# A change to a kernel

A Trainium2 kernel in raw Bass for eight cores. Each change is traced through the code before it is run; then its result is given, and at the end why.

## The inputs

From the reference program:

~~~python
kernel_name = 'mk_prb_d1_jaxref_1024_5dbbf7'
~~~

The reference program's inputs, by name, type and shape, before any split over the cores:

~~~text
L0_attn_x: float32 [32, 2048, 1024]
L0_attn_w_in: float32 [3072, 1024]
L0_attn_w_out: float32 [1024, 1024]
L0_ffn_weight_q: int8 [1024, 1024]
L0_ffn_weight_scale: float32 [1024]
L0_ffn_bias: float32 [1024]
~~~

## The kernel

This version passes the check below. Parts that the changes do not touch are left out, as marked.

~~~python
import numpy as np
import ml_dtypes
import concourse.bass as bass
import concourse.mybir as mybir
from concourse.bass_utils import run_bass_kernel_spmd
from contextlib import ExitStack
F32 = mybir.dt.float32
BF16 = mybir.dt.bfloat16
I8 = mybir.dt.int8
U32 = mybir.dt.uint32
ALU = mybir.AluOpType
AF = mybir.ActivationFunctionType
AX = mybir.AxisListType.X
BF = ml_dtypes.bfloat16
H = 16
E = 1024
TOK = 512
NCORES = 8
SEQ = 2048
SLOPES = [2.0 ** (-(h + 1) * 8.0 / H) for h in range(H)]
MAGIC = 12582912.0
SCALE = 0.125
NE = 7
CENTER = 32.0
NPB = 5
PAIR2 = 3
NXR = 3
ENGS = ("sync", "tensor", "vector", "scalar", "gpsimd")
SEM_OF = {"tensor": "T", "vector": "V", "scalar": "S", "gpsimd": "G"}
TILES = [4, 0, 1, 2, 3]
STEPS = 5
SLOTS = 8
PV_BEAT = {0: 4, 1: 4, 2: 5, 3: 5, 4: 6}
PV_BEAT_ODD = {0: 4, 1: 4, 2: 5, 3: 5, 4: 5}
PER_BLOCK = STEPS * SLOTS
PLAN = [
# ... lines 37 to 46 left out
    [("V", 0, 1), ("V", 0, 2), ("V", 0, 3), None, None],
    [("K", 2, 0), ("Q", 2, 0), ("V", 1, 0), None, None],
    [("K", 3, 0), ("Q", 3, 0), ("V", 1, 1), None, None],
    [("K", 4, 0), ("Q", 4, 0), ("V", 1, 2), None, None],
    [("V", 1, 3), ("K", 5, 0), ("Q", 5, 0), None, None],
    [("K", 6, 0), ("Q", 6, 0), None, None, None],
    [("K", 7, 0), ("Q", 7, 0), None, None, None],
    PLAN[7],
]
XN_LOAD = {(0, 0): 0, (1, 0): 1, (2, 0): 2, (3, 0): 3}
XN_STAT = {(1, 1): 0, (2, 1): 1, (3, 1): 2, (4, 1): 3}
XN_NORM = {(1, 2): 0, (2, 2): 1, (3, 2): 2, (4, 2): 3}
XN_AMAX = {(1, 4): 0, (2, 4): 1, (3, 4): 2, (4, 4): 3}
XN_TURN_DMA = (5, 4)
XN_SCALES = (5, 0)
XR_LOAD_OWN = {(5, 0): 0, (7, 0): 1, (7, 3): 2}
XQ_MAKE_OWN = {(7, 1): 0}
XQ_TURN_OWN = {(7, 3): 0}
XR_LOAD = {(3, 3): 3}
XQ_MAKE = {(0, 2): 1, (1, 3): 2, (4, 2): 3}
XB_MAKE = {(0, 1): 0, (2, 3): 1, (4, 3): 2, (5, 2): 3}
XQ_TURN = {(0, 4): 1, (3, 2): 2, (4, 4): 3}
FROWS_AT = (2, 0)
LAST_SLOT = [("FO", 0, 0), ("FO", 0, 1), ("FO", 1, 0), ("FO", 1, 1), ("FO", 2, 0)]
END_PLAN = {(0, 0): ("F", 2, 1), (0, 2): ("F", 3, 0), (0, 3): ("F", 3, 1), (0, 4): ("P", 0, 0),
            (1, 0): ("P", 0, 1), (1, 1): ("P", 1, 0), (1, 2): ("P", 1, 1), (1, 3): ("P", 2, 0),
            (1, 4): ("P", 2, 1), (2, 0): ("P", 3, 0), (2, 1): ("P", 3, 1)}
LAST_LOAD = {(0, 1): 0, (0, 2): 1, (5, 0): 2, (6, 3): 3}
LAST_MAKE = {(4, 4): 0, (5, 3): 1, (6, 4): 2, (7, 2): 3}
LAST_TURN = {(5, 2): 0, (6, 3): 1, (7, 2): 2, (7, 4): 3}
LAST_BIAS = {(5, 2): 0, (6, 1): 1, (7, 1): 2}
END_BIAS = (0, 0)
FIRST_NORM = {(1, 0): 0, (1, 1): 1, (1, 2): 2, (1, 3): 3}
FIRST_TURN = {(1, 4): 0, (2, 0): 1, (2, 1): 2, (2, 2): 3}
FIRST_WEIGHTS = {(2, 4): (8, 9, 10, 11, 12, 13, 14, 15)}
FIRST_MEAN = {(2, 0): 0, (2, 1): 1, (2, 2): 2, (2, 3): 3}
FIRST_AMAX = {(0, 1): 0, (0, 2): 1, (0, 3): 2, (0, 4): 3}
FIRST_SCALES = (1, 0)
SECOND_LOAD = {(0, 3): 0, (0, 4): 1, (2, 3): 2, (3, 0): 3}
SECOND_STAT = {(1, 4): 0, (2, 1): 1, (3, 3): 2, (4, 1): 3}
SECOND_NORM = {(2, 0): 0, (2, 2): 1, (3, 4): 2, (4, 2): 3}
SECOND_AMAX = {(2, 2): 0, (2, 4): 1, (4, 0): 2, (4, 4): 3}
def _split3(x):
    out = []
    rest = np.asarray(x, np.float64)
    for _ in range(3):
        part = rest.astype(np.float32).astype(BF)
        out.append(part)
        rest = rest - part.astype(np.float64)
    return out
def _host_constants():
    c = {}
    c["ident"] = np.eye(128, dtype=BF)
    jj = np.arange(128)[None, :]
    pp = np.arange(128)[:, None]
    tri = np.zeros((128, 256), BF)
    tri[:, 0:128] = np.where(jj > pp, 0.0, 1.0).astype(BF)
    tri[:, 128:256] = np.where(jj < pp, 0.0, 1.0).astype(BF)
    c["tri"] = tri
    pos = np.arange(512, dtype=np.float64)
    er = np.zeros((2, NE, 2, PAIR2, 512), BF)
    for h in range(2 * PAIR2):
        s8 = 8.0 * SLOPES[h]
        keys = _split3(-s8 * (pos + CENTER + 256.0))
        for slot in range(2):
            sign = 1.0 if slot == 0 else -1.0
            off = _split3(np.full(512, sign * s8 * 256.0))
            rows = [np.full(512, s8).astype(BF)] + keys + off
            for r in range(NE):
                er[h % 2, r, slot, h // 2] = rows[r]
    c["erows"] = er.reshape(2, NE, 2 * PAIR2 * 512)
    kb = np.zeros((128, H - 2 * PAIR2, 8), np.float32)
# ... lines 119 to 125 left out
    for v, (qrow, sign) in enumerate([(np.zeros(512, BF), 1.0), (q, -1.0), (q, 1.0)]):
        rows = [qrow] + [one] * 3 + [(one * BF(sign)).astype(BF)] * 3
        for r in range(NE):
            fr[v, r, :] = rows[r][None, :]
    c["frows"] = fr.reshape(3, NE, 1024)
    return c
class Prog:
    def __init__(self, sem_names):
        self.ops = {e: [] for e in ENGS}
        self.cnt = {s: 0 for s in sem_names}
    def op(self, eng, fn, waits=(), inc=True):
        sem = SEM_OF[eng] if inc else None
        self.ops[eng].append((fn, list(waits), sem, 1))
        if sem is None:
            return None
        self.cnt[sem] += 1
        return (sem, self.cnt[sem])
    def dma(self, eng, dst, src, sem, waits=()):
        self.ops[eng].append((lambda e, d=dst, s=src: e.dma_start(out=d, in_=s), list(waits), sem, 16))
        self.cnt[sem] += 16
        return (sem, self.cnt[sem])
    def turn(self, dst, src, sem, waits=()):
        self.ops["sync"].append((lambda e, d=dst, s=src: e.dma_start_transpose(d, s), list(waits), sem, 16))
        self.cnt[sem] += 16
        return (sem, self.cnt[sem])
    def emit(self, block, sems):
        for eng_name in ENGS:
            ops_list = self.ops[eng_name]
            deco = {"sync": block.sync, "tensor": block.tensor, "vector": block.vector,
                    "scalar": block.scalar, "gpsimd": block.gpsimd}[eng_name]
            def body(eng, ops_list=ops_list):
                seen = {}
                for fn, waits, sem, amt in ops_list:
                    for (s, v) in waits:
                        if v > seen.get(s, 0):
                            eng.wait_ge(sems[s], v)
                            seen[s] = v
                    inst = fn(eng)
                    if sem is not None:
                        inst.then_inc(sems[sem], amt)
            deco(body)
def build_nc(n_seq=4, n_blk=4):
    nc = bass.Bass("TRN2", target_bir_lowering=False)
    NT = n_seq * n_blk
    def dram(name, shape, dt, kind="ExternalInput"):
        return nc.dram_tensor(name, shape, dt, kind=kind).ap()
    xh = dram("x", [NT * TOK, E], F32)
    outh = dram("out", [NT * TOK, E], F32, "ExternalOutput")
    w2h = dram("w2", [16, 128, 1024], F32)
    wvh = dram("wv", [2, 128, 4096], F32)
# ... lines 176 to 185 left out
    with ExitStack() as ctx:
        def sb(name, shape, dt):
            return ctx.enter_context(nc.sbuf_tensor(name, shape, dt))
        wv_sb = sb("wv_sb", [128, 2 * 8 * 512], BF16)
        wout_sb = sb("wout_sb", [128, 8 * 1024], BF16)
        wq_sb = sb("wq_sb", [128, 8 * 1024], BF16)
# ... lines 192 to 195 left out
        tri_sb = sb("tri_sb", [128, 256], BF16)
        xpre = [sb(f"xpre{i}", [128, 1024], F32) for i in range(2)]
        xn = [sb(f"xn{i}", [128, 1024], BF16) for i in range(4)]
        xres = [sb(f"xres{i}", [128, 1024], F32) for i in range(3)]
        xqt = sb("xqt", [128, 512], F32)
        xq = sb("xq", [128, 1024], BF16)
        xqfm = [sb(f"xqfm{i}", [128, 1024], BF16) for i in range(2)]
        xnfm = [sb(f"xnfm{i}", [128, 8 * 512], BF16) for i in range(2)]
        qa = sb("qa", [128, 4 * 512], BF16)
        qb = sb("qb", [128, 4 * 512], BF16)
# ... lines 206 to 212 left out
        ofm = [sb(f"ofm{i}", [128, 8 * 512], BF16) for i in range(2)]
        rbuf = sb("r", [128, 512], F32)
        ubuf = [sb(f"u{i}", [128, 512], F32) for i in range(4)]
        small = sb("small", [128, 126], F32)
        small_at = 0
        def cut(n, w):
            nonlocal small_at
            o = small_at
            small_at += n * w
            return [small[:, o + i * w:o + (i + 1) * w] for i in range(n)]
        stbn = cut(4, 12)
        mv = cut(4, 2)
        veps = cut(4, 1)
        negm = cut(3, 4)
        rstd = cut(3, 4)
        amx = cut(2, 4)
        xs = cut(3, 4)
        rxs = cut(1, 4)[0]
        alpha = cut(3, 4)
        mhalf = cut(1, 1)[0]
        nmr = cut(1, 4)[0]
        def ps(name, cols):
            return ctx.enter_context(nc.psum_tensor(name, [128, cols], F32))
        sc = [ps(f"sc{i}", 1024) for i in range(2)]
        oa = ps("oa", 512)
        ob = ps("ob", 512)
        dn = [ps(f"dn{i}", 512) for i in range(2)]
        dma_sems = (["TN", "TQ0", "TQ1", "C", "CK", "CI", "CW", "CB", "XS2", "XS3", "WV0", "WV1", "WO", "WQ", "EA", "EB", "FA", "FB"]
                    + [f"W{i}" for i in range(4)] + [f"WB{i}" for i in range(16)] + [f"WG{i}" for i in range(4)] + [f"WS{i}" for i in range(4)]
                    + [f"XP{i}" for i in range(2)] + [f"XR{i}" for i in range(NXR)]
                    + [f"ST{i}" for i in range(8)])
        sem_names = ["T", "V", "S", "G"] + dma_sems
        sems = {s: ctx.enter_context(nc.semaphore(s)) for s in sem_names}
        P = Prog(sem_names)
        def kslot(h, slot, c0, w):
            t = ka if h % 2 == 0 else kb
            o = (slot * PAIR2 + h // 2) * 512 + c0
            return t[:, o:o + w]
        def k2slot(p, slot):
            o = (slot * (8 - PAIR2) + p - PAIR2) * 512
            return k2[:, o:o + 512]
        def q2tile(p):
            return q2[:, 512 * (p % 2):512 * (p % 2) + 512]
        def qtile(h, buf, c0, w):
            t = qa if h % 2 == 0 else qb
            return t[:, buf * 512 + c0:buf * 512 + c0 + w]
        def vlhs(h, slot, tc):
            o = ((slot * 4 + tc) * 8 + h // 2) * 192
            return vst[:, o:o + 128] if h % 2 == 0 else vst[:, o + 64:o + 192]
        def vdst(slot, tc, half):
            o = ((slot * 4 + tc) * 8 + half * 4) * 192
            v = vst[:, o:o + 768].rearrange("p (a h d) -> p a h d", a=4, h=3)
            return v[:, :, 0:3:2, :]
        def rows_of(t, tc):
            r = t * TOK + tc * 128
            return slice(r, r + 128)
        dn_free = [[], []]
        dn_next = 0
        sc_free = [[], []]
        o_free = []
        p_free = [[] for _ in range(NPB)]
        r_free = []
        u_free = [[] for _ in range(8)]
        wqk_free = [[] for _ in range(4)]
        wb_free = [[], []]
        wqk_ready = {}
        w2bf_done = {}
        k_done = {}
        q_done = {}
        v_done = {}
        k_seen = {}
        q_seen = {}
        v_seen = {}
        f_ready = {}
        ofm_done = {}
        ofm_free = [[], []]
        xnfm_ready = {}
        xnfm_free = [[], []]
        xpre_ready = {}
        xpre_free = [[], []]
        xn_ready = {}
        xn_free = [[] for _ in range(4)]
        xres_ready = {}
        xres_free = [[] for _ in range(NXR)]
        xb_ready = {}
        xq_ready = {}
        xq_free = []
        xqt_free = []
        xqfm_ready = {}
        xqfm_free = [[], []]
        stats = {}
        u_ready = {}
        sc_done = {}
# ... lines 306 to 310 left out
        after = []
        last_adds = []
        def xsrc(t, tc):
            return xpre[tc % 2] if t > 0 or tc < 2 else xres[tc - 2]
        ci_tok = P.dma("sync", ident_sb[:, :], identh, "CI")
        for tc in range(4):
            xpre_ready[(0, tc)] = P.dma("sync", xsrc(0, tc)[:, :], xh[rows_of(0, tc), :],
                                        f"XP{tc}" if tc < 2 else f"XS{tc}")
        z = []
        for t_, r0, r1 in [(ka, 64, 128), (kb, 0, 64)]:
            z.append(P.op("scalar", lambda e, a=t_, r0=r0, r1=r1: e.memzero(a[r0:r1, :])))
        for t_, r0, r1 in [(qa, 64, 128), (qb, 0, 64)]:
            z.append(P.op("scalar", lambda e, a=t_, r0=r0, r1=r1: e.memzero(a[r0:r1, :])))
        e_tok = [P.dma("sync", ka[64:64 + NE, :], erowh[0], "EA", waits=[z[0]]),
                 P.dma("sync", kb[0:NE, :], erowh[1], "EB", waits=[z[1]])]
        def load_frows(buf, variant, waits):
            a = P.dma("sync", qa[64:64 + NE, buf * 512:buf * 512 + 1024], frowh[variant], "FA", waits=waits)
            b = P.dma("sync", qb[0:NE, buf * 512:buf * 512 + 1024], frowh[variant], "FB")
            return [a, b]
        f_odd = load_frows(2, 2, [z[2], z[3]])
        f_even = load_frows(0, 0, f_odd)
        for buf in range(2):
            f_ready[buf] = f_even
            f_ready[2 + buf] = f_odd
        c_tok = P.dma("sync", tri_sb[:, :], trih, "C")
        kb_tok = P.dma("sync", kbias_sb[:, :], kbiash, "CK")
        late_c = {}
        def load_late_constants():
            late_c["wsb"] = P.dma("sync", wsb_sb[:, :], wsbh, "CW")
            late_c["biasb"] = P.dma("sync", biasb_sb[:, :], biasbh, "CB")
        QK = [(k, p) for p in range(8) for k in ("K", "Q")]
        def fc_of(seq):
            kind, p = QK[seq % 16]
            return 8 + p if kind == "K" else p
        def wtile(seq):
            if seq < 16:
                t_ = wq_sb if seq < 8 else wout_sb
                return t_[:, 1024 * (seq % 8):1024 * (seq % 8) + 1024]
            return wqk[seq % 4][:, :]
        def load_first(seq, waits=()):
            wqk_ready[seq] = P.dma("gpsimd", wtile(seq), w2h[fc_of(seq)], f"WB{seq}", waits=waits)
        def load_wqk(seq):
            if not 16 <= seq < 16 * NT:
                return
            i = seq % 4
            if seq < 32:
                waits = wqk_free[i] + ([w2bf_done[seq - 4]] if seq >= 20 else [])
                wqk_ready[seq] = P.dma("gpsimd", wqk[i][:, :], w2h[fc_of(seq)], f"WG{i}", waits=waits)
            else:
                waits = list(wqk_free[i])
                if seq < 48:
                    waits += [w2bf_done[seq - 16], w2bf_done[28 + i]]
                wqk_ready[seq] = P.dma("sync", wqk[i][:, :], w2bf[fc_of(seq)], f"W{i}", waits=waits)
        def store_wqk(seq):
            if 16 <= seq < 32:
                w2bf_done[seq] = P.dma("sync", w2bf[fc_of(seq)], wqk[seq % 4][:, :], f"WS{seq % 4}",
                                       waits=[wqk_ready[seq]])
# ... lines 368 to 373 left out
        def load_wv0():
            wv_tok.append(P.dma("gpsimd", wv_sb[:, 0:4096], wvh[0], "WV0"))
        def set_ones():
            vones = vst[:, :].rearrange("p (a c) -> p a c", c=192)[:, :, 64:128]
            ones_tok.append(P.op("gpsimd", lambda e: e.memset(vones, 1.0)))
        def load_wv1():
            wv_tok.append(P.dma("gpsimd", wv_sb[:, 4096:8192], wvh[1], "WV1"))
        def load_wq():
            late_w["wq"] = P.dma("gpsimd", wq_sb[:, :], wqh, "WQ", waits=wb_free[0])
        def load_wout():
            late_w["wout"] = P.dma("gpsimd", wout_sb[:, :], wouth, "WO", waits=wb_free[1] + xnfm_ready[1])
        def xn_load(t, tc):
            if (t, tc) not in xpre_ready:
                i = tc % 2
                xpre_ready[(t, tc)] = P.dma("sync", xpre[i][:, :], xh[rows_of(t, tc), :], f"XP{i}",
                                            waits=xpre_free[i])
        def xn_stat(t, tc):
            i, g = tc % 4, t % 3
            x = xsrc(t, tc)
            P.op("vector", lambda e: e.bn_stats(out=stbn[i][:, 0:6], in_=x[:, 0:512]),
                 waits=[xpre_ready[(t, tc)]], inc=False)
            v = P.op("vector", lambda e: e.bn_stats(out=stbn[i][:, 6:12], in_=x[:, 512:1024]))
            v = P.op("vector", lambda e: e.bn_aggr(out=mv[i][:, :], in_=stbn[i][:, :]), waits=[v])
            n = P.op("gpsimd", lambda e: e.tensor_scalar(
                out=negm[g][:, tc:tc + 1], in0=mv[i][:, 0:1], scalar1=-1.0, scalar2=0.0,
                op0=ALU.mult, op1=ALU.add), waits=[v])
            d = P.op("gpsimd", lambda e: e.tensor_scalar(
                out=x[:, :], in0=x[:, :], scalar1=negm[g][:, tc:tc + 1], scalar2=1.0,
                op0=ALU.add, op1=ALU.mult), waits=[n])
            stats[("d", t, tc)] = d
            ve = P.op("gpsimd", lambda e: e.tensor_scalar(
                out=veps[i][:, :], in0=mv[i][:, 1:2], scalar1=1e-5, scalar2=1.0,
                op0=ALU.add, op1=ALU.mult))
            stats[("rstd", t, tc)] = P.op("gpsimd", lambda e: e.tensor_tensor(
                out=rstd[g][:, tc:tc + 1], in0=veps[i][:, :], in1=mhalf[:, :], op=ALU.pow),
                waits=[ve, g_half])
        def xn_first(tc):
            x = xsrc(0, tc)
            P.op("vector", lambda e: e.bn_stats(out=stbn[tc][:, 0:6], in_=x[:, 0:512]),
                 waits=[xpre_ready[(0, tc)]], inc=False)
            v = P.op("vector", lambda e: e.bn_stats(out=stbn[tc][:, 6:12], in_=x[:, 512:1024]))
            v = P.op("vector", lambda e: e.bn_aggr(out=mv[tc][:, :], in_=stbn[tc][:, :]), waits=[v])
            ve = P.op("gpsimd", lambda e: e.tensor_scalar(
                out=veps[tc][:, :], in0=mv[tc][:, 1:2], scalar1=1e-5, scalar2=1.0,
                op0=ALU.add, op1=ALU.mult), waits=[v])
            n = P.op("gpsimd", lambda e: e.tensor_scalar(
                out=negm[0][:, tc:tc + 1], in0=mv[tc][:, 0:1], scalar1=-1.0, scalar2=0.0,
                op0=ALU.mult, op1=ALU.add))
            r = P.op("gpsimd", lambda e: e.tensor_tensor(
                out=rstd[0][:, tc:tc + 1], in0=veps[tc][:, :], in1=mhalf[:, :], op=ALU.pow),
                waits=[ve, g_half])
            m = P.op("gpsimd", lambda e: e.tensor_tensor(
                out=nmr[:, tc:tc + 1], in0=negm[0][:, tc:tc + 1], in1=rstd[0][:, tc:tc + 1], op=ALU.mult),
                waits=[n, r])
            stats[("n", tc)] = n
            stats[("rstd", 0, tc)] = r
            xn_ready[(0, tc)] = P.op("scalar", lambda e: e.activation(
                out=xn[tc][:, :], in_=x[:, :], func=AF.Identity, bias=nmr[:, tc:tc + 1],
                scale=rstd[0][:, tc:tc + 1]), waits=[m])
        def xn_less_mean(tc):
            x = xsrc(0, tc)
            stats[("d", 0, tc)] = P.op("gpsimd", lambda e: e.tensor_scalar(
                out=x[:, :], in0=x[:, :], scalar1=negm[0][:, tc:tc + 1], scalar2=1.0,
                op0=ALU.add, op1=ALU.mult), waits=[stats[("n", tc)], xn_ready[(0, tc)]])
        def xn_norm(t, tc):
            i, g = tc % 4, t % 3
            x = xsrc(t, tc)
            tok = P.op("gpsimd", lambda e: e.tensor_scalar(
                out=xn[tc][:, :], in0=x[:, :], scalar1=rstd[g][:, tc:tc + 1], scalar2=1.0,
                op0=ALU.mult, op1=ALU.mult),
                waits=[stats[("rstd", t, tc)], stats[("d", t, tc)]] + xn_free[tc])
            xn_ready[(t, tc)] = tok
        def xn_amax(t, tc):
            i, g = tc % 4, t % 3
            x = xsrc(t, tc)
            tok = P.op("vector", lambda e: e.tensor_reduce(
                out=amx[t % 2][:, tc:tc + 1], in_=x[:, :], axis=AX, op=ALU.max,
                apply_absolute_value=True), waits=[stats[("d", t, tc)]])
            if t == 0 and tc >= 2:
                xres_free[tc - 2][:] = [tok, xn_ready[(t, tc)]]
            else:
                xpre_free[tc % 2][:] = [tok, xn_ready[(t, tc)]]
            stats[("amx", t, tc)] = tok
        def xn_scales(t):
            g = t % 3
            v = P.op("vector", lambda e: e.tensor_tensor(
                out=rxs[:, :], in0=amx[t % 2][:, :], in1=rstd[g][:, :], op=ALU.mult),
                waits=[stats[("rstd", t, 3)], stats[("amx", t, 3)]])
            v = P.op("vector", lambda e: e.tensor_scalar(
                out=xs[g][:, :], in0=rxs[:, :], scalar1=1e-6, scalar2=1.0 / 127.0,
                op0=ALU.max, op1=ALU.mult), waits=[v])
            v = P.op("vector", lambda e: e.reciprocal(out=rxs[:, :], in_=xs[g][:, :]), waits=[v])
            v = P.op("vector", lambda e: e.tensor_tensor(
                out=alpha[g][:, :], in0=rxs[:, :], in1=rstd[g][:, :], op=ALU.mult), waits=[v])
            stats[("alpha", t)] = v
        def turn(src, ready):
            nonlocal dn_next
            b = dn_next % 2
            dn_next += 1
            bank = dn[b][:, :].bitcast(BF16)
            tok = None
            for ec in range(8):
                tok = P.op("tensor", lambda e, ec=ec: e.transpose(
                    bank[:, 128 * ec:128 * (ec + 1)], src[:, 128 * ec:128 * (ec + 1)], ident_sb[:, :]),
                    waits=(ready + [ci_tok] + dn_free[b]) if ec == 0 else (), inc=(ec == 7))
            return b, bank, tok
        def xn_turn_dma(t):
            for tc in range(4):
                dst = xnfm[t % 2][:, :].rearrange("p (a b) -> p a b", b=512)[:, :, 128 * tc:128 * (tc + 1)]
                tok = P.turn(dst, xn[tc][:, :], "TN", [xn_ready[(t, tc)]] + xnfm_free[t % 2])
            for tc in range(4):
                xn_free[tc] = [tok]
            xnfm_ready[t] = [tok]
        def xn_turn(t, tc):
            b, bank, tok = turn(xn[tc], [xn_ready[(t, tc)]])
            xn_free[tc] = [tok]
            def evac():
                dst = xnfm[t % 2][:, :].rearrange("p (a b) -> p a b", b=512)[:, :, 128 * tc:128 * (tc + 1)]
                src = bank.rearrange("p (a b) -> p a b", a=8)
                if tc == 3:
                    s = P.op("scalar", lambda e: e.copy(out=dst, in_=src), waits=[tok])
                else:
                    s = P.op("vector", lambda e: e.tensor_copy(out=dst, in_=src), waits=[tok])
                dn_free[b] = [s]
                xnfm_ready.setdefault(t, []).append(s)
            after.append(evac)
        def xres_of(t, tc):
            if t == NT - 1 and tc < 2:
                return xpre[tc], xpre_free[tc], f"XP{tc}"
            i = (4 * t + (tc - 2 if t == NT - 1 else tc)) % NXR
            return xres[i], xres_free[i], f"XR{i}"
        def xr_load(t, tc):
            buf, free, sem = xres_of(t, tc)
            xres_ready[(t, tc)] = P.dma("sync", buf[:, :], xh[rows_of(t, tc), :], sem, waits=free)
        def xq_make(t, tc):
            buf, g = xres_of(t, tc)[0], t % 3
            for hf in range(2):
                cols = slice(512 * hf, 512 * hf + 512)
                a = P.op("gpsimd", lambda e, cols=cols: e.tensor_scalar(
                    out=xqt[:, :], in0=buf[:, cols], scalar1=negm[g][:, tc:tc + 1],
                    scalar2=alpha[g][:, tc:tc + 1], op0=ALU.add, op1=ALU.mult),
                    waits=[xres_ready[(t, tc)], stats[("alpha", t)]] + xqt_free)
                v = P.op("gpsimd", lambda e: e.tensor_scalar(
                    out=xqt[:, :], in0=xqt[:, :], scalar1=1.0, scalar2=MAGIC,
                    op0=ALU.mult, op1=ALU.add), waits=[a])
                v = P.op("gpsimd", lambda e, cols=cols: e.tensor_scalar(
                    out=xq[:, cols], in0=xqt[:, :], scalar1=1.0, scalar2=-MAGIC,
                    op0=ALU.mult, op1=ALU.add), waits=[v] + xq_free)
                xqt_free[:] = [v]
            xq_ready[(t, tc)] = v
            stats[("taken", t, tc)] = a
        def xq_bias(t, tc):
            buf = xres_of(t, tc)[0]
            for q in range(4):
                cols = slice(256 * q, 256 * q + 256)
                xb_ready[(t, tc)] = P.op("gpsimd", lambda e, cols=cols: e.tensor_tensor(
                    out=buf[:, cols], in0=buf[:, cols], in1=biasb_sb[:, cols], op=ALU.add),
                    waits=[late_c["biasb"], stats[("taken", t, tc)]])
        def xq_turn(t, tc):
            dst = xqfm[tc % 2][:, :].rearrange("p (a b) -> p a b", a=8)
            tok = P.turn(dst, xq[:, :], f"TQ{tc % 2}", [xq_ready[(t, tc)]] + xqfm_free[tc % 2])
            xq_free[:] = [tok]
            xqfm_ready[(t, tc)] = tok
        def group(n, lhs, rhs, waits):
            nonlocal dn_next
            b = dn_next % 2
            dn_next += 1
            tok = None
            for k in range(n):
                tok = P.op("tensor", lambda e, k=k: e.matmul(
                    out=dn[b][:, :], lhsT=lhs(k), rhs=rhs(k), start=(k == 0), stop=(k == n - 1)),
                    waits=(waits + dn_free[b]) if k == 0 else (), inc=(k == n - 1))
            return b, tok
        def group_kq(kind, t, p):
            seq = 16 * t + QK.index((kind, p))
            w = wtile(seq)
            b, tok = group(8, lambda k: w[:, 128 * k:128 * (k + 1)],
                           lambda k: xnfm[t % 2][:, 512 * k:512 * (k + 1)],
                           [wqk_ready[seq]] + xnfm_ready[t])
            if seq >= 16:
                wqk_free[seq % 4] = [tok]
            else:
                wb_free[seq // 8] = [tok]
            xnfm_free[t % 2] = [tok]
            store_wqk(seq + 2)
            if seq + 4 >= 32:
                load_wqk(seq + 4)
            def evac():
                if 20 <= seq + 4 < 32:
                    load_wqk(seq + 4)
                if p >= PAIR2:
                    if kind == "K":
                        dst, old = k2slot(p, t % 2), k_seen.get((t % 2, p), [])
                    else:
                        dst, old = q2tile(p), q_seen.get(("q2", p % 2), [])
                    v = P.op("vector", lambda e: e.tensor_copy(out=dst, in_=dn[b][:, :]), waits=[tok] + old)
                    dn_free[b] = [v]
                    (k_done if kind == "K" else q_done)[(t, p)] = [v]
                    return
                if kind == "K":
                    o = ((t % 2) * PAIR2 + p) * 512
                    da, db = ka[0:64, o:o + 512], kb[64:128, o:o + 512]
                    old = k_seen.get((t % 2, p), [])
                else:
                    buf = 2 * (t % 2) + p % 2
                    da, db = qa[0:64, buf * 512:buf * 512 + 512], qb[64:128, buf * 512:buf * 512 + 512]
                    old = q_seen.get(buf, [])
                s = P.op("scalar", lambda e: e.copy(out=da, in_=dn[b][0:64, :]), waits=[tok] + old)
                v = P.op("vector", lambda e: e.tensor_copy(out=db, in_=dn[b][64:128, :]), waits=[tok] + old)
                dn_free[b] = [s, v]
                (k_done if kind == "K" else q_done)[(t, p)] = [s, v]
            after.append(evac)
        def group_v(t, half, tc):
            b, tok = group(8, lambda k: xnfm[t % 2][:, 512 * k + 128 * tc:512 * k + 128 * (tc + 1)],
                           lambda k: wv_sb[:, 4096 * half + 512 * k:4096 * half + 512 * (k + 1)],
                           [wv_tok[half]] + xnfm_ready[t])
            xnfm_free[t % 2] = [tok]
            def evac():
                old = v_seen.get((t % 2, half), [])
                s2 = P.op("scalar", lambda e: e.copy(
                    out=vdst(t % 2, tc, half), in_=dn[b][:, :].rearrange("p (a h d) -> p a h d", a=4, h=2)),
                    waits=[tok] + old)
                dn_free[b] = [s2]
                v_done[(t, half)] = s2
            after.append(evac)
        def u_of(t, tc, half):
            i = 2 * tc + half
            if t == NT - 1 and tc >= 2:
                return i, xn[i - 4][:, :].bitcast(F32)
            return i % 4, ubuf[i % 4][:, :]
        def group_f(t, tc, half):
            b, tok = group(8, lambda k: xqfm[tc % 2][:, 128 * k:128 * (k + 1)],
                           lambda k: wq_sb[:, 1024 * k + 512 * half:1024 * k + 512 * (half + 1)],
                           [xqfm_ready[(t, tc)], late_w["wq"]])
            xqfm_free[tc % 2] = [tok]
            ui, u = u_of(t, tc, half)
            g = t % 3
            cols = slice(512 * half, 512 * half + 512)
            def evac():
                v = P.op("vector", lambda e: e.scalar_tensor_tensor(
                    out=u[:, :], in0=dn[b][:, :], scalar=xs[g][:, tc:tc + 1],
                    in1=wsb_sb[:, cols], op0=ALU.mult, op1=ALU.mult),
                    waits=(xn_free[ui - 4] if ui >= 4 else []) + [tok, late_c["wsb"]] + u_free[ui])
                dn_free[b] = [v]
                u_ready[(t, tc, half)] = v
                if t == NT - 1:
                    last_adds.append((t, tc, half))
            after.append(evac)
        def add_rows(t, tc, half, ready):
            _, u = u_of(t, tc, half)
            buf, free, _ = xres_of(t, tc)
            for q in range(2):
                a = P.op("gpsimd", lambda e, q=q: e.tensor_tensor(
                    out=u[:, 256 * q:256 * q + 256], in0=u[:, 256 * q:256 * q + 256],
                    in1=buf[:, 512 * half + 256 * q:512 * half + 256 * q + 256], op=ALU.add),
                    waits=[ready, xb_ready[(t, tc)]])
            free[:] = [a]
            return a
        def group_p(t, tc, half):
            of = ofm[t % 2]
            b, tok = group(8, lambda k: of[:, 512 * k + 128 * tc:512 * k + 128 * (tc + 1)],
                           lambda k: wout_sb[:, 1024 * k + 512 * half:1024 * k + 512 * (half + 1)],
                           [ofm_done[(t, 7)], late_w["wout"]])
            ofm_free[t % 2] = [tok]
            ui, u = u_of(t, tc, half)
            cols = slice(512 * half, 512 * half + 512)
            def evac():
                v = P.op("vector", lambda e: e.tensor_tensor(
                    out=u[:, :], in0=dn[b][:, :], in1=u[:, :], op=ALU.add),
                    waits=[tok, u_ready[(t, tc, half)]])
                dn_free[b] = [v]
                a = v if t == NT - 1 else add_rows(t, tc, half, v)
                st = P.dma("sync", outh[rows_of(t, tc), 512 * half:512 * half + 512], u[:, :],
                           f"ST{ui}", waits=[a])
                u_free[ui] = [st]
            after.append(evac)
        def dense(t, item):
# ... lines 651 to 653 left out
            if kind in ("K", "Q", "V"):
                if 0 <= t < NT:
                    group_v(t, a, c) if kind == "V" else group_kq(kind, t, a)
            elif kind in ("K+", "Q+", "V+"):
                if t + 1 < NT:
                    group_v(t + 1, a, c) if kind == "V+" else group_kq(kind[0], t + 1, a)
            elif kind == "FO":
# ... lines 661 to 663 left out
        def parts(t, j):
            first = t % n_blk == 0
            if j == 4:
                return [(4, 0, 512)]
            if j == 3:
                return [] if first else [(3, 0, 512)]
            cut = 128 * (j + 1)
            return ([] if first else [(j, 0, cut)]) + [(j + 5, cut, 512)]
        def key_of(t, c):
            return (t % 2, c - 4) if c >= 4 else ((t - 1) % 2, c)
        def scores(b, t, p, j):
            todo = parts(t, j)
            if not todo:
                return
            buf = 2 * (t % 2) + p % 2
            waits = (sc_free[b % 2] + k_done[(t, p)] + q_done[(t, p)] + f_ready[buf] + e_tok)
            tok = None
            for hp in range(2):
                h = 2 * p + hp
                for (c, c0, c1) in todo:
                    slot, tc = key_of(t, c)
                    last = hp == 1 and c == todo[-1][0]
                    tok = P.op("tensor", lambda e, h=h, slot=slot, tc=tc, c0=c0, c1=c1, hp=hp: e.matmul(
                        out=sc[b % 2][:, 512 * hp + c0:512 * hp + c1],
                        lhsT=kslot(h, slot, 128 * tc, 128), rhs=qtile(h, buf, c0, c1 - c0),
                        start=True, stop=True), waits=waits, inc=last)
                    waits = ()
            sc_done[b] = tok
            q_seen[buf] = [tok]
            for slot in range(2):
                k_seen[(slot, p)] = [tok]
        def scores2(b, t, p, j):
# ... lines 696 to 702 left out
            for (c, c0, c1) in todo:
                slot, tc = key_of(t, c)
                for hp in range(2):
                    r = slice(64 * hp, 64 * hp + 64)
                    tok = P.op("tensor", lambda e, r=r, slot=slot, tc=tc, c0=c0, c1=c1, hp=hp: e.matmul(
                        out=sc[b % 2][:, 512 * hp + c0:512 * hp + c1],
# ... lines 709 to 731 left out
        def exps(b, t, j):
            todo = parts(t, j)
            if not todo:
                return
            c0 = todo[0][1]
            pt = pbuf[b % NPB][:, :].rearrange("p (h c) -> p h c", h=2)[:, :, c0:512]
            st = sc[b % 2][:, :].rearrange("p (h c) -> p h c", h=2)[:, :, c0:512]
            exp_done[b] = P.op("scalar", lambda e: e.activation(out=pt, in_=st, func=AF.Exp, scale=SCALE),
                               waits=[sc_done[b]] + p_free[b % NPB])
            sc_free[b % 2] = [exp_done[b]]
# ... lines 742 to 781 left out
        def den(t, p, tok):
            r = rbuf
            P.op("scalar", lambda e: e.activation(out=r[0:64, :], in_=oa[64:128, :], func=AF.Ln),
                 waits=[tok] + r_free, inc=False)
            s = P.op("scalar", lambda e: e.activation(out=r[64:128, :], in_=ob[0:64, :], func=AF.Ln))
            return P.op("scalar", lambda e: e.activation(out=r[:, :], in_=r[:, :], func=AF.Exp, scale=-1.0),
                        waits=[s])
        def norm(t, p, tok):
            r = rbuf
            dst = ofm[t % 2]
            old = ofm_free[t % 2] if p == 0 else []
            P.op("vector", lambda e: e.tensor_tensor(
                out=dst[0:64, 512 * p:512 * (p + 1)], in0=oa[0:64, :], in1=r[0:64, :], op=ALU.mult),
                waits=[tok] + old, inc=False)
            v = P.op("vector", lambda e: e.tensor_tensor(
                out=dst[64:128, 512 * p:512 * (p + 1)], in0=ob[64:128, :], in1=r[64:128, :], op=ALU.mult))
            o_free[:] = [v]
            r_free[:] = [v]
            ofm_done[(t, p)] = v
        last_mask = None
        for t in range(-1, NT + 1):
            for slot in range(SLOTS):
                for i in range(STEPS):
                    b = PER_BLOCK * (t + 1) + STEPS * slot + i
                    at = (slot, i)
                    own = 0 <= t < NT
                    j = TILES[i]
                    halves = own and slot >= PAIR2
# ... lines 810 to 828 left out
                    if own:
# ... lines 830 to 835 left out
                        if j in n_tiles:
                            beat = b - i + (PV_BEAT_ODD if halves and slot % 2 else PV_BEAT)[i]
                            pv_plan.setdefault(beat, []).append((b, t, slot, j, j == n_tiles[-1]))
                    if t == NT:
                        if at in END_PLAN:
                            dense(t, END_PLAN[at])
                    else:
                        dense(t, LAST_SLOT[i] if t == NT - 1 and slot == 7 else (PLAN_0 if t == 0 else PLAN)[slot][i])
                    if 0 < t + 1 < NT and at == XN_TURN_DMA:
                        xn_turn_dma(t + 1)
                    if t + 1 == 0 and at in FIRST_TURN:
                        xn_turn(0, FIRST_TURN[at])
                    load_at, make_at, turn_at = (
                        (LAST_LOAD, LAST_MAKE, LAST_TURN) if t == NT - 1
                        else (XR_LOAD_OWN, XQ_MAKE_OWN, XQ_TURN_OWN))
                    if own and at in turn_at:
                        xq_turn(t, turn_at[at])
                    if 0 <= t - 1 < NT - 1 and at in XQ_TURN:
                        xq_turn(t - 1, XQ_TURN[at])
                    for (bp, tp, pp, jp, lastp) in pv_plan.pop(b, []):
# ... lines 856 to 859 left out
                    if t + 1 == 0:
# ... lines 861 to 875 left out
                        if at in FIRST_MEAN:
                            xn_less_mean(FIRST_MEAN[at])
                    elif t + 1 < NT:
                        load, stat, norm_at, amax, scales_at = (
                            (SECOND_LOAD, SECOND_STAT, SECOND_NORM, SECOND_AMAX, XN_SCALES) if t == 0
# ... lines 881 to 884 left out
                            xn_scales(0)
                        if at in load:
                            xn_load(t + 1, load[at])
                        if at in stat:
                            xn_stat(t + 1, stat[at])
                        if at in norm_at:
                            xn_norm(t + 1, norm_at[at])
                        if at in amax:
                            xn_amax(t + 1, amax[at])
                        if at == scales_at:
                            xn_scales(t + 1)
                    if own and at in load_at:
                        xr_load(t, load_at[at])
                    if own and at in make_at:
                        xq_make(t, make_at[at])
                    if 0 <= t - 1 < NT - 1:
                        if at in XR_LOAD:
                            xr_load(t - 1, XR_LOAD[at])
                        if at in XQ_MAKE:
                            xq_make(t - 1, XQ_MAKE[at])
                        if at in XB_MAKE:
                            xq_bias(t - 1, XB_MAKE[at])
                    for item in [k for k in last_adds if (k[0], k[1]) in xb_ready]:
                        last_adds.remove(item)
                        u_ready[item] = add_rows(*item, u_ready[item])
                    if t == NT - 1 and at in LAST_BIAS:
                        xq_bias(t, LAST_BIAS[at])
                    if t == NT and at == END_BIAS:
                        xq_bias(t - 1, 3)
                    if t == 0 and at == (1, 0):
                        for seq in range(16, 20):
                            load_wqk(seq)
                    if t == 0 and at == (2, 0):
                        load_late_constants()
                    if t == 0 and at == (3, 1):
                        load_wq()
                    if t == 0 and at == (7, 2):
                        load_wout()
                    if own and at == FROWS_AT and t % 2 == 1 and t + 1 < NT:
                        fr = load_frows(0, 0 if (t + 1) % n_blk == 0 else 1, q_seen[0] + q_seen[1])
                        f_ready[0] = f_ready[1] = fr
        for f in after:
            f()
        P.ops["sync"].append((lambda e: e.nop(), [(s, P.cnt[s]) for s in dma_sems if P.cnt[s]], None, 1))
        block = ctx.enter_context(nc.Block())
        P.emit(block, sems)
    return nc
def _shard_inputs(L0_attn_x, L0_attn_w_in, L0_attn_w_out, L0_ffn_weight_q,
                  L0_ffn_weight_scale, L0_ffn_bias, n_seq=4, n_cores=NCORES):
    x = np.ascontiguousarray(np.asarray(L0_attn_x, np.float32))
    w_in = np.asarray(L0_attn_w_in, np.float32)
    w_out = np.asarray(L0_attn_w_out, np.float32)
    wq = np.asarray(L0_ffn_weight_q, np.int8)
    ws = np.asarray(L0_ffn_weight_scale, np.float32)
    bi = np.asarray(L0_ffn_bias, np.float32)
    w_inT = np.ascontiguousarray(w_in.T)
# ... lines 941 to 956 left out
def kernel(L0_attn_x, L0_attn_w_in, L0_attn_w_out, L0_ffn_weight_q,
           L0_ffn_weight_scale, L0_ffn_bias):
    in_maps = _shard_inputs(L0_attn_x, L0_attn_w_in, L0_attn_w_out,
                            L0_ffn_weight_q, L0_ffn_weight_scale, L0_ffn_bias)
    nc = build_nc(n_seq=4, n_blk=4)
    res = run_bass_kernel_spmd(nc, in_maps, core_ids=list(range(NCORES)))
    out = np.concatenate([r["out"].reshape(4, SEQ, E) for r in res.results], axis=0)
    return np.ascontiguousarray(out.astype(np.float32))
~~~

## The check

Each version is built for the chip and then run in the instruction-level simulator with its race detector on. The run must end, and the outputs must be finite and agree with the reference within bounds. A version can fail by a data race, a semaphore race, a deadlock, NaN or inf, wrong values, a read of memory that it has not written, or a refusal by the build. The simulator fills memory that was never written with NaN and refuses most reads of bytes that still belong to an earlier tile. The race detector takes semaphore waits and drains, with what follows from them, as order. Queue order serves between TensorE's matmuls and transposes, except in the row-tile case below; on another engine it does not order a compute instruction's write after an earlier compute instruction's read, whatever the distance. It also counts as data races, when nothing orders them, two engines on one PSUM bank and 32-partition quadrant, reads included; two matmuls from different row tiles of one tiling mode into one bank and quadrant; and two Pool instructions in which different Q7 cores both read or both write the same 16 partitions, the cores being counted from each operand's start partition. A wait on an engine's compute instruction covers its earlier compute instructions. Most reads of SBUF or PSUM bytes last written under another tensor's name are refused, padding included.

## Change 1, to the kernel above

~~~diff
--- before.py
+++ after.py
@@ -71,11 +71,10 @@
 END_PLAN = {(0, 0): ("F", 2, 1), (0, 2): ("F", 3, 0), (0, 3): ("F", 3, 1), (0, 4): ("P", 0, 0),
             (1, 0): ("P", 0, 1), (1, 1): ("P", 1, 0), (1, 2): ("P", 1, 1), (1, 3): ("P", 2, 0),
             (1, 4): ("P", 2, 1), (2, 0): ("P", 3, 0), (2, 1): ("P", 3, 1)}
-LAST_LOAD = {(0, 1): 0, (0, 2): 1, (5, 0): 2, (6, 3): 3}
-LAST_MAKE = {(4, 4): 0, (5, 3): 1, (6, 4): 2, (7, 2): 3}
-LAST_TURN = {(5, 2): 0, (6, 3): 1, (7, 2): 2, (7, 4): 3}
-LAST_BIAS = {(5, 2): 0, (6, 1): 1, (7, 1): 2}
-END_BIAS = (0, 0)
+LAST_LOAD = {(0, 1): 0, (0, 2): 1, (1, 3): 2, (1, 4): 3}
+LAST_MAKE = {(3, 4): 0, (4, 4): 1, (5, 4): 2, (6, 3): 3}
+LAST_TURN = {(4, 2): 0, (5, 2): 1, (6, 2): 2, (7, 1): 3}
+LAST_BIAS = {(4, 3): 0, (5, 2): 1, (6, 1): 2, (7, 1): 3}
 FIRST_NORM = {(1, 0): 0, (1, 1): 1, (1, 2): 2, (1, 3): 3}
 FIRST_TURN = {(1, 4): 0, (2, 0): 1, (2, 1): 2, (2, 2): 3}
 FIRST_WEIGHTS = {(2, 4): (8, 9, 10, 11, 12, 13, 14, 15)}
@@ -275,6 +274,7 @@
         u_free = [[] for _ in range(8)]
         wqk_free = [[] for _ in range(4)]
         wb_free = [[], []]
+        wv_free = [[], []]
         wqk_ready = {}
         w2bf_done = {}
         k_done = {}
@@ -498,14 +498,38 @@
                 xnfm_ready.setdefault(t, []).append(s)
             after.append(evac)
         def xres_of(t, tc):
-            if t == NT - 1 and tc < 2:
-                return xpre[tc], xpre_free[tc], f"XP{tc}"
-            i = (4 * t + (tc - 2 if t == NT - 1 else tc)) % NXR
+            if t == NT - 1:
+                if tc < 2:
+                    return xpre[tc], xpre_free[tc], f"XP{tc}"
+                return wv_sb[:, 2048 * (tc - 2):2048 * (tc - 1)].bitcast(F32), wv_free[0], f"XS{tc}"
+            i = (4 * t + tc) % NXR
             return xres[i], xres_free[i], f"XR{i}"
         def xr_load(t, tc):
             buf, free, sem = xres_of(t, tc)
             xres_ready[(t, tc)] = P.dma("sync", buf[:, :], xh[rows_of(t, tc), :], sem, waits=free)
+        def xqfm_of(t, tc):
+            if t == NT - 1:
+                return wv_sb[:, 4096 + 1024 * tc:5120 + 1024 * tc], wv_free[1]
+            return xqfm[tc % 2][:, :], xqfm_free[tc % 2]
+        def xq_make_last(tc):
+            t = NT - 1
+            buf, g = xres_of(t, tc)[0], t % 3
+            for hf in range(2):
+                cols = slice(512 * hf, 512 * hf + 512)
+                tmp = xn[hf][:, :].bitcast(F32)
+                a = P.op("vector", lambda e, cols=cols, tmp=tmp: e.tensor_scalar(
+                    out=tmp, in0=buf[:, cols], scalar1=negm[g][:, tc:tc + 1],
+                    scalar2=alpha[g][:, tc:tc + 1], op0=ALU.add, op1=ALU.mult),
+                    waits=[xres_ready[(t, tc)], stats[("alpha", t)]] + xn_free[hf] + xnfm_free[NT % 2])
+                v = P.op("vector", lambda e, hf=hf, tmp=tmp: e.tensor_scalar(
+                    out=xnfm[NT % 2][:, 1024 * tc + 512 * hf:1024 * tc + 512 * hf + 512], in0=tmp,
+                    scalar1=MAGIC, scalar2=MAGIC, op0=ALU.add, op1=ALU.subtract), waits=[a])
+            xq_ready[(t, tc)] = v
+            stats[("taken", t, tc)] = a
         def xq_make(t, tc):
+            if t == NT - 1:
+                xq_make_last(tc)
+                return
             buf, g = xres_of(t, tc)[0], t % 3
             for hf in range(2):
                 cols = slice(512 * hf, 512 * hf + 512)
@@ -530,9 +554,12 @@
                     out=buf[:, cols], in0=buf[:, cols], in1=biasb_sb[:, cols], op=ALU.add),
                     waits=[late_c["biasb"], stats[("taken", t, tc)]])
         def xq_turn(t, tc):
-            dst = xqfm[tc % 2][:, :].rearrange("p (a b) -> p a b", a=8)
-            tok = P.turn(dst, xq[:, :], f"TQ{tc % 2}", [xq_ready[(t, tc)]] + xqfm_free[tc % 2])
-            xq_free[:] = [tok]
+            dst, free = xqfm_of(t, tc)
+            dst = dst.rearrange("p (a b) -> p a b", a=8)
+            src = xnfm[NT % 2][:, 1024 * tc:1024 * tc + 1024] if t == NT - 1 else xq[:, :]
+            tok = P.turn(dst, src, f"TQ{tc % 2}", [xq_ready[(t, tc)]] + free)
+            if t < NT - 1:
+                xq_free[:] = [tok]
             xqfm_ready[(t, tc)] = tok
         def group(n, lhs, rhs, waits):
             nonlocal dn_next
@@ -588,6 +615,7 @@
                            lambda k: wv_sb[:, 4096 * half + 512 * k:4096 * half + 512 * (k + 1)],
                            [wv_tok[half]] + xnfm_ready[t])
             xnfm_free[t % 2] = [tok]
+            wv_free[half][:] = [tok]
             def evac():
                 old = v_seen.get((t % 2, half), [])
                 s2 = P.op("scalar", lambda e: e.copy(
@@ -602,10 +630,11 @@
                 return i, xn[i - 4][:, :].bitcast(F32)
             return i % 4, ubuf[i % 4][:, :]
         def group_f(t, tc, half):
-            b, tok = group(8, lambda k: xqfm[tc % 2][:, 128 * k:128 * (k + 1)],
+            rows, free = xqfm_of(t, tc)
+            b, tok = group(8, lambda k: rows[:, 128 * k:128 * (k + 1)],
                            lambda k: wq_sb[:, 1024 * k + 512 * half:1024 * k + 512 * (half + 1)],
                            [xqfm_ready[(t, tc)], late_w["wq"]])
-            xqfm_free[tc % 2] = [tok]
+            free[:] = [tok]
             ui, u = u_of(t, tc, half)
             g = t % 3
             cols = slice(512 * half, 512 * half + 512)
@@ -909,8 +938,6 @@
                         u_ready[item] = add_rows(*item, u_ready[item])
                     if t == NT - 1 and at in LAST_BIAS:
                         xq_bias(t, LAST_BIAS[at])
-                    if t == NT and at == END_BIAS:
-                        xq_bias(t - 1, 3)
                     if t == 0 and at == (1, 0):
                         for seq in range(16, 20):
                             load_wqk(seq)
~~~

### Trace

1. Hunks in order.
 - Schedule tables: LAST_LOAD, LAST_MAKE, LAST_TURN and LAST_BIAS move earlier. END_BIAS goes, and row tile 3 joins LAST_BIAS.
 - `wv_free` is added, two lists.
 - `xres_of` for t = 15 puts tc 2 and 3 into wv_sb half 0 as F32, on semaphores XS2 and XS3.
 - `xqfm_of` for t = 15 puts the turned rows into wv_sb half 1.
 - `xq_make_last` runs on Vector, with xn[0] and xn[1] as scratch and xnfm[0] as output.
 - `xq_turn` for t = 15 reads xnfm[0] and still signals TQ0 or TQ1, but no longer uses `xq_free`.
 - `group_v` records `wv_free`, and `group_f` uses `xqfm_of`.
 - The END_BIAS call is removed.

2. Sizes of the new operands. NT = 16. tc = 2 takes wv_sb bf16 columns 0:2048 and tc = 3 takes 2048:4096, each 1024 F32 columns, 4-byte aligned. The turned rows take 4096+1024*tc to 5120+1024*tc, and tc = 3 ends at 8192, the end of wv_sb. xnfm[0] has 4096 columns, filled in four blocks of 1024. All are in bounds, and Vector may use them. Bitcast of a column slice at an even offset leaves shape [128, 1024].

3. Is wv_sb half 0 still needed when the loads come at (1,3) and (1,4)? PLAN is left out in part. PLAN_0 has V 0,1 to V 0,3 at (0,0) to (0,2), and pairs 0 to 3 need half 0 for their PV work. The load waits `wv_free[0]`, the latest half-0 group, and TensorE completes matmuls in order. For half 1, PLAN_0 has V 1,3 at (4,0), and the first turn comes at (4,2), after that step's dense call. The wait on `wv_free[1]` then covers it. That PLAN's V rows match PLAN_0's is not printed, so this rests on the visible rows.

4. xnfm[0]: its readers are block 14's projections. `xn_turn_dma(16)` never runs, because of `0 < t + 1 < NT`. `xq_make_last` waits `xnfm_free[NT % 2]`, the last of those readers. The write is ordered.

5. Program order of make, turn and bias at t = 15.
 - tc 0: make (3,4), turn (4,2), bias (4,3).
 - tc 1: make (4,4), turn (5,2), bias (5,2).
 - tc 2: make (5,4), turn (6,2), bias (6,1).
 - tc 3: make (6,3), turn (7,1), bias (7,1).
 Every dictionary entry exists before it is read. The bias waits `stats[("taken", t, tc)]`, the second half's `a`, which also covers the first half's. FO 2,0 at (7,4) and F 3,0 at the end come after their turns.

6. Scratch xn[0]: make(15,1) overwrites what make(15,0)'s `v` read, and `a` does not wait on that `v`. Queue order alone would not serve on Vector. Between (3,4) and (4,4) several groups run. A later group waits `dn_free[b]`, a Vector token issued after the `v`, and its evacuation makes Vector wait on the group's token. That round trip orders the pair. Inside one make, halves use different xn tiles and `v` waits `a`. The later u tiles in xn[0..3] come at (7,4) or later and follow the same way.

7. XS2 and XS3 go from 16 to 32. The first use was waited on at block -1 by `xn_first`, and the second load follows a TensorE token many blocks later. No mixing there.

8. TQ0 and TQ1 need the same question: is each turn ordered after the completion of the previous turn on its semaphore? In the old code a turn waited `xq_ready`, and `xq_make` had waited `xq_free`, the previous turn's full count; `xqfm_free` also followed the group that waited on the semaphore. The new t = 15 turn waits only `[xq_ready[(t, tc)]] + free`, with `free` = `wv_free[1]`, and the new make waits xres_ready, alpha, xn_free and xnfm_free. None of these carries TQ0 or TQ1.

9. Sequence of turns on Sync in block 15, with block 14's among them (XQ_TURN):
 - (14,1) at (0,4) on TQ1
 - (14,2) at (3,2) on TQ0
 - (15,0) at (4,2) on TQ0
 - (14,3) at (4,4) on TQ1
 - (15,1) at (5,2) on TQ1
 - (15,2) at (6,2) on TQ0
 - (15,3) at (7,1) on TQ1
 
 Take (14,3) and (15,1). (14,3) waits for the GpSimd make emitted at (4,2). Its only completion wait is in `group_f(14, 3, 0)`, through `xqfm_ready[(t, tc)]`, since no later `xq_make` on GpSimd takes `xq_free` any more: block 15's are on Vector.

10. Can some other wait on Sync stand in between? For (15,1): the Vector make was emitted at (4,4), before any F 3 group of block 14 could be evacuated, because the turn itself is emitted in that step after dense. `wv_free[1]` is a V 1,x token from earlier in block 15. Weight loads that make Sync wait on TensorE come from `load_wqk(seq + 4)`. At K 6 the index is 252 + 4 = 256, refused by `16 <= seq < 16 * NT`, so none arise in slot 5. PLAN_0 puts K 6 and Q 6 at (5,0) and (5,1); where block 15 has F and P is in the left-out PLAN. A store at that point waits on a P group preceding F 3. Sync therefore issues (15,1) while (14,3) may be in flight.

11. Consequence: let TQ1's value after (14,3) be N. TensorE waits TQ1 >= N for it, but (15,1) adds up to 16 more to the same semaphore. The Trainium skill's DMA page says that with two DMAs in flight on one semaphore the wait can pass on the later one's increments before the first has landed, and that queue order does not order completions. Different increments can meet that wait. The operands are separate (xqfm[1] and wv_sb), so what is shared is first the semaphore; a stale read of xqfm[1] would follow from it.

12. TQ0 between (14,2) and (15,0) has the same form. GpSimd's make(14,3) waits TQ0 at (4,2), emitted after the (15,0) turn, and its G token is not among that turn's waits. Whether F 2,0 lies before K 5, whose load makes Sync wait on TensorE, is in the left-out PLAN. Either way the TQ1 pair stands on the printed tables.

13. Other pairs: (15,0) to (15,2) on TQ0 and (15,1) to (15,3) on TQ1. F 0 and F 1 of block 15 come in slot 7, so (15,2) at (6,2) is issued with no wait on (15,0)'s count. The same hazard occurs wholly within printed tables: LAST_SLOT puts the first FO at (7,0), and nothing earlier waits for (15,0). (15,3) at (7,1) likewise precedes FO 1,0 at (7,2).

14. Weighing: shapes, memory rules, numerics and reuse of buffers close. The TQ semaphores lost the chain that kept one turn in flight per semaphore, certain for (15,0)/(15,2) whatever PLAN holds. The forecast is a semaphore race, with a data race on the turned rows as its possible companion.

Verdict before the run: it fails with a semaphore race (chance of passing: 8 in 100).

### Result

The version failed with a semaphore race.

~~~text
SemaphoreRace: PE (I-11638) waits for semaphore $105 TQ0 >= 480, which can be met by SP (I-1178) (incremented it to 480) and also by SP (I-1187) (incremented it to 496): on hardware the wait may pass after either.
~~~

## Trying a fix

Step 12 found this pair. TQ0 gains 32 per block, so I-1178 reaching 480 is turn (14,2), I-1187 reaching 496 is turn (15,0), and the PE wait is `group_f(14, 2, 0)`. Block 15 needs one semaphore per turn, which also mends the pairs of steps 9 and 13.

~~~diff
--- before.py
+++ after.py
@@ -239,5 +239,5 @@
         dma_sems = (["TN", "TQ0", "TQ1", "C", "CK", "CI", "CW", "CB", "XS2", "XS3", "WV0", "WV1", "WO", "WQ", "EA", "EB", "FA", "FB"]
                     + [f"W{i}" for i in range(4)] + [f"WB{i}" for i in range(16)] + [f"WG{i}" for i in range(4)] + [f"WS{i}" for i in range(4)]
-                    + [f"XP{i}" for i in range(2)] + [f"XR{i}" for i in range(NXR)]
+                    + [f"XP{i}" for i in range(2)] + [f"XR{i}" for i in range(NXR)] + [f"TL{i}" for i in range(4)]
                     + [f"ST{i}" for i in range(8)])
         sem_names = ["T", "V", "S", "G"] + dma_sems
@@ -558,5 +558,6 @@
             dst = dst.rearrange("p (a b) -> p a b", a=8)
             src = xnfm[NT % 2][:, 1024 * tc:1024 * tc + 1024] if t == NT - 1 else xq[:, :]
-            tok = P.turn(dst, src, f"TQ{tc % 2}", [xq_ready[(t, tc)]] + free)
+            tok = P.turn(dst, src, f"TL{tc}" if t == NT - 1 else f"TQ{tc % 2}",
+                         [xq_ready[(t, tc)]] + free)
             if t < NT - 1:
                 xq_free[:] = [tok]
~~~

TQ0 and TQ1 now end with block 14, whose turns keep their `xq_free` chain, and each of TL0 to TL3 gains 16 once, so no later turn can meet an earlier wait. The kernel's semaphores rise from 63 to 67, of the 256 on the core, of which some are reserved. The remaining risk is a fault that this one hid, most likely the reuse of scratch xn[0] and xn[1] between makes on Vector, whose order rests partly on groups in the left-out PLAN. Chance of passing: 84 in 100.

The patched version passed the check.

The run confirms that one semaphore per turn of block 15 cures the fault. It tests neither hunk alone nor the patched version on a chip. No wait is added before a turn and no overlap given up; the cost is four semaphores and the closing waits on them. Which of TensorE's waits on (14,2) comes first depends on the order of the halves in the left-out PLAN, so `group_f(14, 2, 0)` is likely rather than shown.

## Why change 1 failed

The rule that decides is the one on the Trainium skill's DMA page: a semaphore shared by two DMAs in flight can reach the first one's full count on parts of both. A wait for the first alone is safe only if the second's increments are ordered after that wait or after the first's own increments. Otherwise the two need separate semaphores, or the wait has to count both, as the waits on `TN` count all four turns of a block.

Before the change two waits protected the turns. Each waited for a GpSimd `xq_make`, which had waited on `xq_free`, and `xqfm_free` held the group that had waited for the semaphore. `xq_make_last` and `xqfm_of` dropped both.

On a chip, early increments of (15,0) can stand in for missing ones of (14,2), so TensorE may read stale xqfm[0].

The trace in hindsight. The forecast of a semaphore race was right. Step 8 decided it, by finding that the new turn had lost the waits that carried TQ0 and TQ1. It is too broad for (15,3): by (7,1) `wv_free[1]` holds a block 15 group for row tile 0, going by `LAST_SLOT`, and that group had waited for (15,0) on TQ0. This does not cover (15,1) on TQ1, so the pair of (15,1) and (15,3) in step 13 stands. The reported pair is the one that step 12 left open because F 2,0 lies in the left-out PLAN; the result shows that no wait covered it. Steps 9 to 11 and 13 followed other pairs with the same cause, and the message names none of them. Steps 3 and 6 and part of step 10 rested on left-out rows or on unseen positions. The pass of the patched version, in the simulator, supports steps 3 and 6. The companion data race of step 14 was not reported.

To carry over. When a change moves a producer to another engine or gives a DMA a new destination, list which dropped waits had kept one transfer in flight per semaphore. Disjoint buffers do not make a shared semaphore safe.
